# A change to a kernel

A Trainium2 kernel in raw Bass. Each change is traced through the code before it is run; then its result is given, and at the end why.

## The inputs

From the reference program:

~~~python
kernel_name = 'mk_conv_attn_hybrid_d2_conv_nhwc512_r4_eab28d'
~~~

The reference program's inputs, by name, type and shape:

~~~text
x: float32 [8, 16, 16, 128]
L0_conv_learnable_q: float32 [1, 16, 128]
L0_conv_learnable_kv: float32 [1, 16, 128]
L0_conv_pe1: float32 [1, 8, 1, 16]
L0_conv_pe2: float32 [1, 8, 16, 1]
L0_conv_w_q: float32 [128, 128]
L0_conv_b_q: float32 [128]
L0_conv_w_kvx: float32 [128, 256]
L0_conv_b_kvx: float32 [256]
L0_conv_w_kvy: float32 [128, 256]
L0_conv_b_kvy: float32 [256]
L0_conv_w_q2: float32 [128, 128]
L0_conv_b_q2: float32 [128]
L0_conv_f1w1: float32 [128, 128]
L0_conv_f1b1: float32 [128]
L0_conv_f1w2: float32 [128, 128]
L0_conv_f1b2: float32 [128]
L0_conv_f2w1: float32 [128, 128]
L0_conv_f2b1: float32 [128]
L0_conv_f2w2: float32 [128, 128]
L0_conv_f2b2: float32 [128]
L1_attn_W_in: float32 [128, 384]
L1_attn_b_in: float32 [384]
L1_attn_W_out: float32 [128, 128]
L1_attn_b_out: float32 [128]
L1_ffn_W_router: float32 [128, 8]
L1_ffn_W1: float32 [8, 128, 512]
L1_ffn_b1: float32 [8, 512]
L1_ffn_W2: float32 [8, 512, 128]
L1_ffn_b2: float32 [8, 128]
~~~

## The kernel

This version passes the check below. Parts that the changes do not touch are left out, as marked.

~~~python
from contextlib import ExitStack
import concourse.bass as bass
from concourse import mybir
F32 = mybir.dt.float32
F32R = mybir.dt.float32r
BF16 = mybir.dt.bfloat16
U32 = mybir.dt.uint32
I32 = mybir.dt.int32
ALU = mybir.AluOpType
ACT = mybir.ActivationFunctionType
AX = mybir.AxisListType
P = 128
IMAGES = 8
SIDE = 16
TOK = SIDE * SIDE
TILES = TOK // P
C = 128
HEADS = 8
DK = C // HEADS
AGENTS = 16
CELL = 4
EXPERTS = 8
HID = 512
HB = HID // P
GROUP = 4
SCALE = DK ** -0.5
WARM = 10
WARM_AT = 6
QHI, QLO, KHI, KLO = range(4)
BATCHES = ((0, 1), (1, 2), (2, 4), (4, 6), (6, 8))
WIDE = 2
BATCH_OF = {i: g for g, (lo, hi) in enumerate(BATCHES) for i in range(lo, hi)}
STACKED = 3
K_FIRST = 64
K_DOT = K_FIRST + STACKED * DK
K_ALL = K_DOT + 2
QUAD = 4
QROW = P // QUAD
S_UNITS = (("row0", 0), ("row1", 0), ("row1", 2), ("row0", 4), ("row1", 4), ("row1", 6))
E_UNITS = (("col1", 0), ("col0", 0), ("col0", 2), ("col1", 4), ("col0", 4), ("col0", 6))
UNITS = 6
S_RING = UNITS + 1
PICKS = 2
ROW = C + 1
TOKENS = IMAGES * TOK
REGION = TOKENS
SPAN_BLOCKS = REGION // P
TABLES = {3: (0, 9), 5: (9, 17), 7: (17, 39)}
BLOCKS = 39
TABLE_OF = {b: i for i, (lo, hi) in TABLES.items() for b in range(lo, hi)}
LAST = IMAGES - 1
ZEROS = 24
NB = 22
EARLY = 8
ROWS_IN = 8
ROWS_OUT = 4
W_RING = 6
W_ROW = HID + HB
CHUNK = 4
C_ID = 0
C_GRP = C_ID + P
C_CAUSAL = C_GRP + P
C_BEFORE = C_CAUSAL + P
C_BD = C_BEFORE + P
C_BDS = C_BD + HEADS
C_IOTA = C_BDS + HEADS
C_COUNT = C_IOTA + EXPERTS
C_FIRST = C_COUNT + NB
C_FULL = C_FIRST + EXPERTS
C_E16 = C_FULL + EXPERTS * SPAN_BLOCKS
C_UPTO = C_E16 + EXPERTS
C_PART = C_UPTO + EXPERTS * EXPERTS
C_POW = C_PART + 1
C_N = C_POW + 2
W_KVYK, W_KVYV, W_Q, W_Q2T, W_F1W1, W_KT, W_F1W2, W_V, W_F2W1, W_F2W2, W_AQ, W_AK, W_AV, W_AO = range(14)
W_N = 14
W_SETUP = 6
(B_KYK, B_KYV, B_Q, B_PE1, B_PE2, B_F1B1, B_F1B2, B_F2B1, B_F2B2, B_AQ, B_AK, B_Q2) = range(12)
B_N = 12
R_BV, R_BAV, R_BO = range(3)
R_N = 3
class Signal:
    def __init__(self, ctx, nc, name, per=1):
        self.sem = ctx.enter_context(nc.semaphore(name))
        self.per = per
    def nth(self, i, k=1):
        return i * self.per + k
    def before(self, i):
        return i * self.per
class Ring:
    def __init__(self, ctx, nc, name, size):
        self.sems = [ctx.enter_context(nc.semaphore(f"{name}{n}")) for n in range(size)]
        self.size = size
    def of(self, b):
        return self.sems[b % self.size]
    def done(self, b):
        return 16 * (b // self.size + 1)
    def total(self, n, count):
        return 16 * len(range(n, count, self.size))
FRAME = 16
FIRST = 48
L0_STAGES = {
    "xg": 0, "s1": 1, "p1": 3, "pt": 4, "z": 6, "zs": 7, "o": 9, "s2": 10, "v": 10, "p2": 12, "qt": 14,
    "f": 15, "y": 17, "ys": 18, "w": 19, "x1": 21, "ln": 23, "xl": 24, "lt": 25, "q": 26, "k": 28, "va": 30}
AT_STAGES = {
    "st": -16, "S0": -13, "S1": -12, "S2": -11, "S3": -10, "S4": -9, "S5": -8, "mt": -6, "mr": -5, "E0": 0,
    "E1": 1, "E2": 3, "E3": 4, "E4": 7, "E5": 10, "V0": 6, "V1": 12, "oc": 13, "oT": 14, "on": 15, "ot": 15,
    "wo": 16, "n2": 19, "nt": 21, "lg": 22, "cum": 25, "tab": 27}
L0_BEGIN = (
    1, 4, 32, 64, 98)
MO_BEGIN = (
    127, 133, 137, 142, 145, 149, 152, 157, 161, 167, 171, 173, 176, 181, 182, 185, 188, 194, 195, 198, 199,
    203, 205, 206, 208, 210, 213, 215, 217, 219, 221, 223, 225, 227, 230, 232, 235, 237, 239)
MO_STAGES = {
    "load": -6, "X": 0, "H": 3, "Y": 6}
LATER = {
    "sp": {"nt": -2, "X": 4, "tab": -1, "mt": -3, "V0": 2, "on": -2, "V1": 2, "E4": -1, "load": -2},
    "pool": {"pt": -1, "Y": 1, "H": -2, "v": -1, "k": -2, "wo": -1, "V1": -3, "o": 1, "S5": -3, "n2": -2,
        "f": 1, "ln": 1, "x1": 1, "S4": -3, "load": 2, "z": 1, "xg": 1, "ot": 1, "xl": 2, "w": -3, "X": -1,
        "q": 1},
    "act": {"H": 1, "va": 4, "Y": -2, "qt": 1, "X": 1, "S3": -2, "load": -2, "ys": 3, "p2": -2, "S0": 1,
        "V0": -1, "S5": 1, "tab": -2},
    "pe": {"st": -2, "p1": 3, "load": 2},
    "dve": {"load": 4, "pt": 1, "mr": 2, "on": -1, "V1": 5, "qt": 3, "H": 4, "ln": -1, "E2": -1}}
TICKS = MO_BEGIN[BLOCKS - 1] + 16
def by_tick(engine, begins, stages):
    at = {}
    for name, off in stages.items():
        for n, begin in enumerate(begins):
            at.setdefault(begin + off + LATER[engine].get(name, 0), []).append((name, n))
    return at
class Ticks:
    def __init__(self, engine):
        self.at = by_tick(engine, [FIRST + FRAME * i for i in range(IMAGES)], AT_STAGES)
        self.l0 = by_tick(engine, L0_BEGIN, L0_STAGES)
        self.mo = by_tick(engine, MO_BEGIN, MO_STAGES)
    def run(self, at_part, l0_part, mo_part, begin=None):
        for tick in range(TICKS):
            if begin and tick < FIRST:
                begin(WARM)
            for what, i in self.at.get(tick, ()):
                at_part(what, i)
            for what, g in self.l0.get(tick, ()):
                l0_part(what, g)
            for what, b in self.mo.get(tick, ()):
                mo_part(what, b)
def hybrid_block(nc, xT, consts, weights, cols, rows, agents, w_router, w1, w2, b2, rows_in, rows_out, out):
    ctx = ExitStack()
    with ctx:
        def sb(name, shape, dt=F32):
            return ctx.enter_context(nc.sbuf_tensor(name, shape, dt))
        def sig(name, per=1):
            return Signal(ctx, nc, name, per)
        WTOK = WIDE * TOK
        WT = WIDE * TILES
        x_all = sb("x_all", [P, IMAGES * TOK])
        cst = sb("cst", [P, C_N])
        W = sb("W", [P, W_N, P])
        col = sb("col", [P, B_N])
        row = sb("row", [P, R_N, P])
        agt = sb("agt", [P, 2, AGENTS])
        wr = sb("wr", [P, EXPERTS])
        w2s = sb("w2s", [P, EXPERTS, HB, C])
        b2r = sb("b2r", [P, EXPERTS, C])
        ident = cst[:, C_ID:C_ID + P]
        grp = cst[:, C_GRP:C_GRP + P]
        bd = cst[:, C_BD:C_BD + HEADS]
        bds = cst[:, C_BDS:C_BDS + HEADS]
        before = cst[:, C_BEFORE:C_BEFORE + P]
        iota = cst[:, C_IOTA:C_IOTA + EXPERTS]
        count = cst[:, C_COUNT:C_COUNT + NB]
        full_at = cst[:, C_FULL:C_FULL + EXPERTS * SPAN_BLOCKS].rearrange("p (e m) -> p e m", e=EXPERTS)
        e16 = cst[:, C_E16:C_E16 + EXPERTS]
        upto = cst[:, C_UPTO:C_UPTO + EXPERTS * EXPERTS].rearrange("p (a e) -> p a e", a=EXPERTS)
        part_no = cst[:, C_PART:C_PART + 1]
        power = cst[:, C_POW:C_POW + 2]
        identb = sb("identb", [P, P], BF16)[:, :]
        causalb = sb("causalb", [P, P], BF16)[:, :]
        beforeb = sb("beforeb", [P, P], BF16)
        onesb = sb("onesb", [P, P], BF16)
        gst = sb("gst", [P, IMAGES, 6])
        gmv = sb("gmv", [P, IMAGES, 2])
        gmean = sb("gmean", [P, IMAGES])
        gdev = sb("gdev", [P, IMAGES])
        gvar = sb("gvar", [P, IMAGES])
        gn = sb("gn", [P, IMAGES, 2])
        kvq = sb("kvq", [P, 3, AGENTS])
        kvqd = sb("kvqd", [P, 3, HEADS, AGENTS])
        bq2b = sb("bq2b", [P, P])
        fold = sb("fold", [P, 4, P])
        m1, c1, m2, mkq = (fold[:, n, :] for n in range(4))
        zb = sb("zb", [P, 1])
        zh = sb("zh", [P, 1])
        half_w = sb("half_w", [P, 2, P])
        wq_s = sb("wq_s", [P, P])
        bq_s = sb("bq_s", [P, 1])
        xg = sb("xg", [P, WTOK])
        xx = sb("xx", [P, WTOK])
        s1 = sb("s1", [P, WT, P])
        s1m = sb("s1m", [P, WT * HEADS])
        s1c = sb("s1c", [P, WT, P])
        e1 = sb("e1", [P, WT, P])
        e1s = sb("e1s", [P, WT * HEADS])
        e1r = sb("e1r", [P, WT * HEADS])
        p1 = sb("p1", [P, WT, P])
        p1T = sb("p1T", [P, WTOK])
        zt = sb("zt", [P, WTOK])
        zz = sb("zz", [P, WTOK])
        zs = sb("zs", [P, WTOK])
        oT = sb("oT", [P, WTOK])
        s2m = sb("s2m", [P, WIDE])
        s2s = sb("s2s", [P, WIDE])
        s2r = sb("s2r", [P, WIDE])
        e2 = sb("e2", [P, WIDE, TOK])
        p2 = sb("p2", [P, WTOK])
        p2T = sb("p2T", [P, WT, P])
        vx = sb("vx", [P, WT, P])
        fm = sb("fm", [P, WIDE, HEADS, AGENTS])
        fin = sb("fin", [P, WIDE, AGENTS])
        yt = sb("yt", [P, WIDE * AGENTS])
        yz = sb("yz", [P, WIDE * AGENTS])
        ys = sb("ys", [P, WIDE * AGENTS])
        fe = sb("fe", [P, WIDE * AGENTS, CELL])
        x1T = sb("x1T", [P, WTOK])
        lst = sb("lst", [P, WT, 6])
        lmv = sb("lmv", [P, WT, 2])
        lve = sb("lve", [P, WT])
        lrs = sb("lrs", [P, WT])
        lnb = sb("lnb", [P, WT])
        ln1 = sb("ln1", [P, WT, P])
        xl = sb("xl", [P, WT, P])
        ln1T = sb("ln1T", [P, WTOK])
        split = sb("split", [P, 4, WTOK], F32R)
        stack = sb("stack", [P, 2, HEADS, 2, TOK], F32R)
        v = sb("v", [P, 2, WT, HEADS, QROW])
        oc = sb("oc", [P, 2, TOK])
        nm = sb("nm", [P, TILES, HEADS])
        mT = sb("mT", [P, 2, TOK], F32R)
        ec0 = sb("ec0", [P, HEADS, TOK])
        ec1 = sb("ec1", [P, HEADS, P])
        rinv = sb("rinv", [P, TILES, HEADS])
        ao = sb("ao", [P, TILES, P])
        aT = sb("aT", [P, TOK])
        t2 = sb("t2", [P, IMAGES * TILES, P])
        nst = sb("nst", [P, TILES, 6])
        nmv = sb("nmv", [P, TILES, 2])
        nve = sb("nve", [P, TILES])
        nrs = sb("nrs", [P, TILES])
        lnx = sb("lnx", [P, IMAGES * TILES, PICKS, ROW])
        ln2T = sb("ln2T", [P, TOK])
        lg = sb("lg", [P, TILES, EXPERTS])
        top = sb("top", [P, TILES, 8])
        tix = sb("tix", [P, TILES, 8], U32)
        tif = sb("tif", [P, TILES, 2])
        td = sb("td", [P, TILES])
        te = sb("te", [P, TILES])
        ta = sb("ta", [P, TILES])
        tw = sb("tw", [P, IMAGES * TILES, PICKS])
        pick = sb("pick", [P, PICKS, TILES, EXPERTS])
        hot = sb("hot", [P, TILES, EXPERTS], BF16)
        place = sb("place", [P, TILES, EXPERTS])
        taken = sb("taken", [P, IMAGES, EXPERTS])
        chosen = sb("chosen", [P, PICKS, TILES, EXPERTS])
        slotf = sb("slotf", [P, PICKS, TILES])
        slot = sb("slot", [P, IMAGES, PICKS, TILES], U32)
        fge = sb("fge", [P, EXPERTS, SPAN_BLOCKS])
        ffull = sb("ffull", [P, EXPERTS])
        fnew = sb("fnew", [P, EXPERTS])
        fupto = sb("fupto", [P, EXPERTS, EXPERTS])
        fsum = sb("fsum", [P, EXPERTS])
        foff = sb("foff", [P, EXPERTS])
        fstep = sb("fstep", [P, EXPERTS])
        fgone = sb("fgone", [P, EXPERTS])
        fdone = sb("fdone", [P, EXPERTS])
        fpast = sb("fpast", [P, NB, EXPERTS])
        fprod = sb("fprod", [P, NB, EXPERTS])
        fexp = sb("fexp", [P, NB])
        frow = sb("frow", [P, NB])
        fleft = sb("fleft", [P, NB])
        fskip = sb("fskip", [P, NB])
        tab_e = {i: sb(f"tab_e{i}", [P, hi - lo], I32) for i, (lo, hi) in TABLES.items()}
        tab_r = {i: sb(f"tab_r{i}", [P, hi - lo], I32) for i, (lo, hi) in TABLES.items()}
        xb = sb("xb", [P, ROWS_IN, ROW])
        goes = sb("goes", [P, BLOCKS], U32)
        w1b = sb("w1b", [P, W_RING, W_ROW])
        xbT = sb("xbT", [P, 2, P])
        hT = sb("hT", [P, 2, HB, P])
        y = sb("y", [P, ROWS_OUT, P])
        zero = hT[:, :, :, :].rearrange("p a k n -> p (a k n)")[:, 0:EXPERTS * REGION * ROW // P // ZEROS]
        back = stack[:, 0, :, :, :].bitcast(F32).rearrange("p h q n -> p (h q n)").rearrange("p (t k c) -> p t k c", k=PICKS, c=C)
        bL, bM, bA, bT = (ctx.enter_context(nc.psum_tensor(f"b{n}", [P, 4 * P], F32)) for n in "LMAT")
        bS = [ctx.enter_context(nc.psum_tensor(f"bS{n}", [P, 4 * P], F32)) for n in range(2)]
        bE = [ctx.enter_context(nc.psum_tensor(f"bE{n}", [P, 4 * P], F32)) for n in range(2)]
        def tiles(ap):
            return ap.rearrange("p (t n) -> p t n", n=P)
        sem = lambda name: ctx.enter_context(nc.semaphore(name))
        ld_c, ld_s, ld_w, ld_2, ld_b = (sem(n) for n in ("ld_c", "ld_s", "ld_w", "ld_2", "ld_b"))
        ld_x = [sem(f"ld_x{n}") for n in range(2)]
        su_stack, su_zero, su_one, su_cast, su_dve, su_pe, su_act, su_pow, su_half, su_id, su_clear = (
            sem(n) for n in ("su_stack", "su_zero", "su_one", "su_cast", "su_dve", "su_pe", "su_act", "su_pow", "su_half",
                             "su_id", "su_clear"))
        su_rows = sem("su_rows")
        l0_xg, l0_xx = sig("l0_xg"), sig("l0_xx")
        l0_s1, l0_s1b, l0_m1, l0_s1c, l0_e1 = sig("l0_s1"), sig("l0_s1b"), sig("l0_m1"), sig("l0_s1c"), sig("l0_e1")
        l0_sum, l0_r1, l0_p1, l0_pt, l0_ptc = sig("l0_sum"), sig("l0_r1"), sig("l0_p1"), sig("l0_pt"), sig("l0_ptc")
        l0_z, l0_zt, l0_zs = sig("l0_z"), sig("l0_zt"), sig("l0_zs")
        l0_o, l0_ot, l0_base = sig("l0_o"), sig("l0_ot"), sig("l0_base")
        l0_s2, l0_m2, l0_e2, l0_r2, l0_p2 = sig("l0_s2"), sig("l0_m2"), sig("l0_e2"), sig("l0_r2"), sig("l0_p2")
        l0_v, l0_vx, l0_qt, l0_qtc = sig("l0_v"), sig("l0_vx"), sig("l0_qt"), sig("l0_qtc")
        l0_f, l0_fm, l0_fin = sig("l0_f"), sig("l0_fm"), sig("l0_fin")
        l0_y, l0_yz, l0_yt, l0_ys = sig("l0_y"), sig("l0_yz"), sig("l0_yt"), sig("l0_ys")
        l0_w, l0_fe, l0_x1 = sig("l0_w"), sig("l0_fe"), sig("l0_x1")
        ln_x1, ln_st, ln_mv, ln_ve, ln_rs, ln_nb = (sig(n) for n in ("ln_x1", "ln_st", "ln_mv", "ln_ve", "ln_rs", "ln_nb"))
# ... lines 314 to 328 left out
        rt_chosen, rt_sum, rt_slot = sig("rt_chosen"), sig("rt_sum"), sig("rt_slot")
        rt_sent = {i: sem(f"rt_sent{i}") for i in TABLES}
        tb_dve, tb_ready = sem("tb_dve"), sem("tb_ready")
        mo_in, mo_out = Ring(ctx, nc, "mo_in", ROWS_IN), Ring(ctx, nc, "mo_out", ROWS_OUT)
# ... lines 333 to 337 left out
        def place_of(i):
            return i - BATCHES[BATCH_OF[i]][0] + (1 if BATCH_OF[i] == 1 else 0)
        def part_of(g):
            at = place_of(BATCHES[g][0])
            to = at + BATCHES[g][1] - BATCHES[g][0]
            return slice(at, to), slice(at * TILES, to * TILES), slice(at * TOK, to * TOK)
        def banks_of(g):
            return (bE[0], bE[1]) if g == 1 else (bL, bM)
        def tokens_of(i):
            return slice(place_of(i) * TOK, (place_of(i) + 1) * TOK)
        def mo_banks(b):
            if b < EARLY:
                return bL[:, 0:P], bM, bL[:, P:2 * P]
            return bL[:, 0:P], bS[b % 2], bM[:, 0:P]
        def begin(b):
            i = TABLE_OF[b]
            return i, b - TABLES[i][0]
        def expert(eng, b):
            i, n = begin(b)
            return eng.value_load(tab_e[i][0:1, n:n + 1], min_val=0, max_val=EXPERTS - 1)
        SENT = {}
        for i in range(IMAGES):
            SENT[i] = min(n for n in TABLES if n >= i)
        SENT_N = {n: 16 * PICKS * TILES * sum(1 for i in range(IMAGES) if SENT[i] == n) for n in TABLES}
        @block.sync
        def _(sp):
# ... lines 364 to 392 left out
            def mo_part(what, b):
                if what == "load":
                    i, n = begin(b)
                    if n == 0:
                        sp.wait_ge(tb_ready, 1 + list(TABLES).index(i))
                        sp.wait_ge(rt_sent[i], SENT_N[i])
                    row_no = sp.value_load(tab_r[i][0:1, n:n + 1], min_val=0, max_val=EXPERTS * REGION - P)
# ... lines 400 to 487 left out
            def mo_part(what, b):
                if what == "Y":
                    goes_to = goes[:, b:b + 1] if TABLE_OF[b] == LAST else xb[:, b % ROWS_IN, C:C + 1].bitcast(U32)
                    pool.wait_ge(mo_yb.sem, mo_yb.nth(b))
                    pool.indirect_dma_start(
                        out=rows_out, out_offset=bass.IndirectOffsetOnAxis(ap=goes_to, axis=0),
                        in_=y[:, b % ROWS_OUT, :], in_offset=None, bounds_check=PICKS * TOKENS - 1,
                        oob_is_err=False).then_inc(mo_out.of(b), 16)
# ... lines 496 to 612 left out
            def mo_part(what, b):
                if what == "H":
                    act.wait_ge(mo_h.sem, mo_h.nth(b))
                    if b >= 2:
                        act.wait_ge(mo_y.sem, mo_y.nth(b - 2))
                    for k in range(HB):
                        last = act.activation(hT[:, b % 2, k, :], mo_banks(b)[1][:, k * P:(k + 1) * P], ACT.Relu,
                                              bias=w1b[:, b % W_RING, HID + k:HID + k + 1])
                    last.then_inc(mo_r.sem, 1)
            Ticks("act").run(at_part, l0_part, mo_part)
        @block.tensor
        def _(pe):
# ... lines 625 to 837 left out
            def mo_part(what, b):
# ... lines 839 to 865 left out
                if what == "Y":
                    i, n = begin(b)
                    if n == 0:
                        pe.wait_ge(tb_ready, 1 + list(TABLES).index(i))
                    e = expert(pe, b)
                    if b == 0:
# ... lines 872 to 882 left out
            def keep_warm(n):
                for _ in range(n):
                    pe.matmul(bA[:, 0:P], identb, causalb, start=True, stop=True)
            Ticks("pe").run(at_part, l0_part, mo_part, keep_warm)
        @block.vector
        def _(dve):
            done = [0]
            def after(ins):
                done[0] += 1
                ins.then_inc(su_dve, 1)
                dve.wait_ge(su_dve, done[0])
# ... lines 894 to 1066 left out
            def at_part(what, i):
# ... lines 1068 to 1155 left out
                if what == "tab":
                    if i in TABLES:
                        table(i)
                    shares = tw[:, i * TILES:(i + 1) * TILES, :]
# ... lines 1160 to 1166 left out
            def then(ins):
                told[0] += 1
                ins.then_inc(tb_dve, 1)
                dve.wait_ge(tb_dve, told[0])
            def table(i):
                lo, hi = TABLES[i]
                nb = hi - lo
                wide = [P, nb, EXPERTS]
# ... lines 1175 to 1212 left out
            def mo_part(what, b):
                if what == "X":
# ... lines 1215 to 1218 left out
                    if TABLE_OF[b] == LAST:
                        n = b - TABLES[LAST][0]
                        dve.tensor_tensor(goes[:, b:b + 1], xb[:, b % ROWS_IN, C:C + 1].bitcast(I32), fskip[:, n:n + 1],
                                          ALU.max)
# ... lines 1223 to 1242 left out
def kernel(**inputs):
# ... lines 1244 to 1247 left out
    A = {k[len("L1_attn_"):]: np.asarray(v) for k, v in inputs.items() if k.startswith("L1_attn_")}
    M = {k[len("L1_ffn_"):]: np.asarray(v) for k, v in inputs.items() if k.startswith("L1_ffn_")}
# ... lines 1250 to 1259 left out
    each = np.arange(EXPERTS)
    consts[:, C_COUNT:C_COUNT + NB] = np.arange(NB)
    consts[:, C_FIRST:C_FIRST + EXPERTS] = REGION * each
    consts[:, C_FULL:C_FULL + EXPERTS * SPAN_BLOCKS] = \
# ... lines 1264 to 1287 left out
    for name in arrays:
        a = arrays[name] = np.ascontiguousarray(arrays[name])
        args[name] = nc.dram_tensor(name, a.shape, mybir.dt.from_np(a.dtype), kind="ExternalInput").ap()
    args["rows_in"] = nc.dram_tensor("rows_in", (EXPERTS * REGION, ROW), F32, kind="Internal").ap()
    args["rows_out"] = nc.dram_tensor("rows_out", (PICKS * TOKENS, C), F32, kind="Internal").ap()
    out = nc.dram_tensor("out", (IMAGES * TILES, P, C), F32, kind="ExternalOutput").ap()
# ... lines 1294 to 1297 left out
~~~

## The check

Each version is built for the chip and then run in the instruction-level simulator with its race detector on. The run must end, and the outputs must be finite and agree with the reference within bounds. A version can fail by a data race, a semaphore race, a deadlock, NaN or inf, wrong values, a read of memory that it has not written, or a refusal by the build. The simulator fills memory that was never written with NaN and refuses most reads of bytes that still belong to an earlier tile. The race detector takes semaphore waits and drains, with what follows from them, as order. Queue order serves between TensorE's matmuls and transposes, except in the row-tile case below; on another engine it does not order a compute instruction's write after an earlier compute instruction's read, whatever the distance. It also counts as data races, when nothing orders them, two engines on one PSUM bank and 32-partition quadrant, reads included; two matmuls from different row tiles of one tiling mode into one bank and quadrant; and two Pool instructions in which different Q7 cores both read or both write the same 16 partitions, the cores being counted from each operand's start partition. A wait on an engine's compute instruction covers its earlier compute instructions. Most reads of SBUF or PSUM bytes last written under another tensor's name are refused, padding included.

## Change 1, to the kernel above

~~~diff
--- before.py
+++ after.py
@@ -45,12 +45,12 @@
 TOKENS = IMAGES * TOK
 REGION = TOKENS
 SPAN_BLOCKS = REGION // P
-TABLES = {3: (0, 9), 5: (9, 17), 7: (17, 39)}
+TABLES = {3: (0, 9), 5: (9, 17), 6: (17, 21), 7: (21, 39)}
 BLOCKS = 39
 TABLE_OF = {b: i for i, (lo, hi) in TABLES.items() for b in range(lo, hi)}
 LAST = IMAGES - 1
 ZEROS = 24
-NB = 22
+NB = 18
 EARLY = 8
 ROWS_IN = 8
 ROWS_OUT = 4
@@ -109,8 +109,8 @@
 L0_BEGIN = (
     1, 4, 32, 64, 98)
 MO_BEGIN = (
-    127, 133, 137, 142, 145, 149, 152, 157, 161, 167, 171, 173, 176, 181, 182, 185, 188, 194, 195, 198, 199,
-    203, 205, 206, 208, 210, 213, 215, 217, 219, 221, 223, 225, 227, 230, 232, 235, 237, 239)
+    127, 133, 137, 142, 145, 149, 152, 157, 161, 167, 171, 173, 176, 181, 182, 185, 188, 189, 190, 191,
+    192, 194, 195, 198, 199, 203, 205, 206, 208, 210, 213, 215, 217, 219, 221, 223, 225, 227, 230)
 MO_STAGES = {
     "load": -6, "X": 0, "H": 3, "Y": 6}
 LATER = {
~~~

### Trace

1. The hunks.
 - `TABLES` gains `6: (17, 21)`, and 7 becomes `(21, 39)`. This touches `TABLE_OF`, `SENT`, `SENT_N`, `rt_sent`, `tab_e6`, `tab_r6` and the `tb_ready` counts.
 - `NB` goes from 22 to 18. This touches the `cst` offsets, `count`, `fpast`, `fprod`, `fexp`, `frow`, `fleft` and `fskip`.
 - `MO_BEGIN` changes from index 17 on. This touches the issue order of load, X, H and Y, and so the use of `xb`, `w1b`, `xbT`, `hT`, `bL`, `bS` and `bM`.

2. Are 21 full blocks certain after image 6? Seven images send 7·256·2 = 3584 rows, and at most 8·127 = 1016 of them lie in partial blocks. 2568/128 is above 20, so at least 21 blocks are full. The same sum gives 9 and 17 for the older tables. The total is at most 39 blocks. The split is sound.

3. Widths: the spans are 9, 8, 4 and 18, so `nb` never exceeds 18. `fskip[:, n:n + 1]` runs n = 0..17. `C_FIRST = C_COUNT + NB` and `consts[:, C_COUNT:C_COUNT + NB] = np.arange(NB)` move together. Nothing is read past its end.

4. Signals: `SENT[6]` = 6 and `SENT[7]` = 7, so `SENT_N[6]` = `SENT_N[7]` = 16·2·2 = 64. `sp.wait_ge(tb_ready, 1 + list(TABLES).index(i))` asks for 3 at block 17 and 4 at block 21. The body of `table` is partly left out; `if i in TABLES: table(i)` calls it once for each key. Blocks 17–20 take their destination from `xb[..., C]`, while `goes` is written and read for 21–38 alike.

5. Table ticks: DVE "tab" falls at 48+96+27 = 171 for image 6 and 187 for image 7. SP load 17 is at 189−6−2 = 181, and load 21 is at 186. DVE X of block 17 is at 189, after both tables. No cycle arises here.

6. `xb` ring, 8 slots: load 24 on SP is at 199−8 = 191 and needs block 16's scatter, Pool tick 188+6+1 = 195. DVE X(24) is at 199, after DVE tick 194 for Y(16), and PE likewise. The printed SP code shows no work of block 16 that would come behind load 24. For `w1b`, 6 slots, the smallest B[k]−B[k−6] is 195−188 = 7, above H's offset of 3. Both rings close.

7. `hT` and `bS`, two slots each: PE H(b) refills `bS[b % 2]` after ACT's H(b−2), which waits for PE Y(b−4) through `act.wait_ge(mo_y.sem, mo_y.nth(b - 2))`. PE Y(b−4) is at B[b−4]+6 and PE H(b) at B[b]+3, so the difference must exceed 3. For b = 20 it is 192−188 = 4. This closes with one tick to spare.

8. `xbT` has two slots (`[P, 2, P]`), while its PSUM source is a single region: `mo_banks` returns `bL[:, 0:P]` for every b. The PE X and H bodies and part of DVE's X are left out, so the waits are taken from the buffers.
 - PE X(b) refills `bL[:, 0:P]`, so it must wait for DVE's X(b−1) copy out of it.
 - DVE X(b−1) overwrites `xbT[:, (b−1) % 2]`, so it must wait for PE H(b−3), the last reader of that slot.
 
 Hence PE must issue H(b−3) before X(b). PE has no `LATER` entry for X or H, so X(b) is at B[b] and H(b−3) at B[b−3]+3.

9. What happens on a tie? `by_tick` loops over `stages.items()` in the order load, X, H, Y, so all X entries of a tick precede its H entries. B[b]−B[b−3] must therefore exceed 3. In the old list the near cases are 199−194 = 5, 208−203 = 5 and 210−205 = 5, all above 3. In the new list B[16..20] = 188, 189, 190, 191, 192, so B[19]−B[16] = 3 and B[20]−B[17] = 3.

10. Trip at tick 191: PE reaches X(19) before H(16). X(19) waits for DVE X(18) to empty `bL[:, 0:P]`. DVE X(18), tick 190, writes `xbT[:, 0]` and waits for H(16), which still reads block 16 there. H(16) stands behind X(19) in the PE queue. The Trainium skill's TensorE page allows only LDWEIGHTS to be pulled ahead, with MATMULs staying in program order, and a wait held by the sequencer stops what follows. The three waits form a ring: PE X(19), DVE X(18), PE H(16).

11. Could either wait be absent? Without the first, the transpose would overwrite `bL` while DVE reads it; without the second, DVE would overwrite `xbT` under a matmul. Each would be a race at some block of the old list, so both are needed by the kernel above, which passes.

12. Weighing: the table split, widths and signal counts hold. The compressed begins 188–192 close a cycle between PE and DVE on every schedule, since each queue's order is fixed. The forecast is a deadlock at block 19, with a data race as the lesser possibility should one hidden wait be looser than the buffers need.

Verdict before the run: it deadlocks (chance of passing: 8 in 100).

### Result

The version deadlocked.

~~~text
DeadlockException: Deadlock detected!
simulate(): machine quiescent with 6 timeline(s) still parked — deadlock:
  Core 0: PE waits for DVE, DVE waits for PE.
  Core 0: PE is stuck at I-4657 (EventSemaphore, just before kernel.py:849): mo_xc (Sem242) is 18 and must be >= 19. DVE I-7191 (TensorCopy, kernel.py:1218) would add 1, but DVE is stuck at it; 20 more instructions would add to it.
  Core 0: DVE is stuck at I-7191 (TensorCopy, kernel.py:1218): mo_h (Sem243) is 16 and must be >= 17. PE I-4665 (Matmult, kernel.py:863) would add 1, but comes 6 instructions after I-4657, where PE is stuck; 22 more instructions would add to it.
  Core 0: ACT is stuck at I-2156 (EventSemaphore, just before kernel.py:619): mo_h (Sem243) is 16 and must be >= 17. PE I-4665 (Matmult, kernel.py:863) would add 1, but comes 6 instructions after I-4657, where PE is stuck; 22 more instructions would add to it.
  Core 0: PL is stuck at I-1572 (RegisterMove, just before kernel.py:492): mo_yb (Sem246) is 15 and must be >= 16. DVE I-7206 (TensorTensor, kernel.py:1230) would add 1, but comes 8 instructions after I-7191, where DVE is stuck; 23 more instructions would add to it.
  Core 0: SP is stuck at I-7861 (FusedRegOps, just before kernel.py:406): mo_r (Sem244) is 16 and must be >= 17. ACT I-2160 (Activation, kernel.py:619) would add 1, but comes 4 instructions after I-2156, where ACT is stuck; 22 more instructions would add to it.
~~~

## Trying a fix

Step 10 already found this ring. PE waits at kernel.py:849 for `mo_xc` 19, block 18's copy; DVE waits at kernel.py:1218 for `mo_h` 17, block 16's H, six instructions behind PE's wait. By step 9, the begins need `B[b] - B[b-3] > 3`; indices 19, 20, 21 and also 22 break it.

~~~diff
--- before.py
+++ after.py
@@ -110,6 +110,6 @@
     1, 4, 32, 64, 98)
 MO_BEGIN = (
-    127, 133, 137, 142, 145, 149, 152, 157, 161, 167, 171, 173, 176, 181, 182, 185, 188, 189, 190, 191,
-    192, 194, 195, 198, 199, 203, 205, 206, 208, 210, 213, 215, 217, 219, 221, 223, 225, 227, 230)
+    127, 133, 137, 142, 145, 149, 152, 157, 161, 167, 171, 173, 176, 181, 182, 185, 188, 190, 191, 193,
+    194, 195, 197, 198, 199, 203, 205, 206, 208, 210, 213, 215, 217, 219, 221, 223, 225, 227, 230)
 MO_STAGES = {
     "load": -6, "X": 0, "H": 3, "Y": 6}
~~~

Begins 16 to 25 become 188, 190, 191, 193, 194, 195, 197, 198, 199, 203. Their three-block gaps are at least 4, so each H(b-3) precedes X(b) on PE; the four-block gaps exceed 3 as well. The list keeps 39 entries and both new tables. The `xb` and `w1b` rings keep their slack. What remains is the left-out body of `table` and waits that the earlier deadlock hid. Chance of passing: 80 in 100.

The patched version passed the check.

The run confirms that blocks 16 to 38 get through with the new begins; the patched version was not run on a chip. "indices 19, 20, 21 and also 22 break it" is false: only 19 and 20 had a difference of 3, while 21 and 22 had 4. The patch cures the order. It starts blocks 17 to 22 one or two ticks later. Listing "H" before "X" in `MO_STAGES` would also turn the tie, untested.

## Why change 1 failed

The rule comes from one PSUM region and two `xbT` slots: PE must issue H(b−3) before X(b). With H at +3 and X filed before H on a tie, B[b] − B[b−3] must exceed 3. The kernel before the change was protected by its spacing, whose smallest such difference was 5.

A chip would hang too (not run): the skill's TensorE page keeps MATMULs in program order, the VectorE queue is strict FIFO, and its hang page names unsatisfiable semaphore waits as a cause.

The trace in hindsight. The forecast of the trace was right. Steps 8 to 10 decided it, and they hold.

Recounted: the block bound of step 2, the ticks of steps 5 and 6, the difference 4 in step 7, the old minimum 5 and new minimum 3 in step 9.

Steps 8 and 11 inferred two waits from the buffers, as the PE and DVE bodies are left out; the message settles that both exist. The patched version keeps the table split and `NB` at 18 and passes, which settles the doubts over them in this check. The race named in step 12 as the lesser possibility did not occur.

To carry over. When begin ticks of a software pipeline are compressed, recompute for every block the distance that the smallest buffers demand between stages on one in-order queue. Here a one-region PSUM source and a two-slot copy need B[b] − B[b−3] above the H offset of 3, because X is issued before H on a tie.
